# A change to a kernel

A Trainium2 kernel in Tile for eight cores. Each change is traced through the code before it is run; then its result is given, and at the end why.

## The inputs

From the reference program:

~~~python
kernel_name = 'mk_adj_preln_d2_adj_r2_e12f38'
~~~

The reference program's inputs, by name, type and shape, before any split over the cores:

~~~text
x: bfloat16 [10000, 128]
adj: bfloat16 [10000, 10000]
L0_gnn_item_feat: bfloat16 [10000, 128]
L0_gnn_W_item: bfloat16 [128, 128]
L0_gnn_b_item: bfloat16 [128]
L0_gnn_W_user: bfloat16 [128, 128]
L0_gnn_b_user: bfloat16 [128]
L1_gnn_gcn_w: bfloat16 [128, 128]
L1_gnn_gcn_b: bfloat16 [128]
L1_gnn_ln_g: bfloat16 [128]
L1_gnn_ln_b: bfloat16 [128]
L1_gnn_w_in: bfloat16 [128, 512]
L1_gnn_conv_w: bfloat16 [256, 4]
L1_gnn_conv_b: bfloat16 [256]
L1_gnn_w_xp: bfloat16 [256, 40]
L1_gnn_w_dt: bfloat16 [8, 256]
L1_gnn_b_dt: bfloat16 [256]
L1_gnn_A_log: bfloat16 [256, 16]
L1_gnn_D_skip: bfloat16 [256]
L1_gnn_w_out: bfloat16 [256, 128]
~~~

## The kernel

This version passes the check below.

~~~python
import numpy as np
import concourse.bass as bass
from concourse import mybir
BF = mybir.dt.bfloat16
F32 = mybir.dt.float32
ACT = mybir.ActivationFunctionType
ALU = mybir.AluOpType
GROUPS = [list(range(8))]
W = 1250
NCH = 10
START = [128 * k for k in range(9)] + [1122]
NSP = 28
EPS = 1e-5
PB = [(0, 448), (448, 448), (896, 354)]
CARRY = [7, 6, 3]
def input_shard_spec():
    c8 = ("core_a", "core_b", "hbm")
    return {"x": (c8, None), "L0_gnn_item_feat": (c8, None)}
def plan(nsp, h0=24.0, t_dma=12.0, lat=4.5):
    LD, TR, P1, P2 = 2.1, 1.78, 5.45, 1.07
    nb = 4 * NCH
    eng = {"PE": 12.0, "DVE": 14.0, "ACT": 14.0}
    done = {}
    out = []
    free = [(0.0, i) for i in range(nsp)]
    slot = {}
    ld_end = []
    dma = t_dma
    for b in range(4):
        dma += LD
        ld_end.append(dma)
    p2_left = [(i, m) for i in range(NCH) for m in range(5)]
    p2_cnt = [0] * NCH
    chains = {}
    nextb = 0
    nextp1 = 0
    pend = {"PE": [], "DVE": [], "ACT": []}
    CH = [("relu", "ACT", .3), ("xp", "PE", .2), ("st", "DVE", .3), ("rs", "ACT", .22), ("xc", "DVE", .27), ("mn", "ACT", .5)]
    GC = [("z2", "ACT", .3), ("g", "PE", .2), ("rr", "ACT", .3), ("stg", "DVE", .3), ("rsg", "ACT", .22), ("hn", "DVE", .2),
          ("tp", "PE", .1), ("ht", "ACT", .3)]
    XL = [("xs", "DVE", 3.4), ("xr", "ACT", .22), ("xn", "DVE", .1)] + [("xa%d" % k, "ACT", .6) for k in range(NCH)]
    def add(seq, idx, key, t):
        if idx < len(seq):
            nm, e, d = seq[idx]
            pend[e].append((t, nm, d, seq, idx, key))
        elif seq is CH:
            done["H1", key] = t + lat
        elif seq is XL:
            done["h0T"] = t
    add(XL, 0, 0, 22.0)
    while p2_left or any(pend.values()) or nextp1 < NCH:
        best = None
        for e in ("PE", "DVE", "ACT"):
            cand = []
            for it in pend[e]:
                cand.append((max(eng[e], it[0]), 0, it[0], ("p", it)))
            if e == "DVE" and nextb < nb:
                c, rb = divmod(nextb, 4)
                ok = True
                t = ld_end[nextb] + 2.0 if nextb < len(ld_end) else 1e9
                if rb == 0:
                    if len(free) >= 5:
                        t = max(t, sorted(free)[4][0])
                    else:
                        ok = False
                if ok:
                    cand.append((max(eng[e], t), 1, t, ("tr", c, rb)))
            if e == "PE":
                if nextp1 < NCH and ("tr", nextp1) in done:
                    t = max(done["tr", nextp1] + .2, h0)
                    cand.append((max(eng[e], t), 1, t, ("p1", nextp1)))
                for (i, m) in p2_left:
                    if ("p1", i) in done and ("H1", 2 * m) in done and ("H1", 2 * m + 1) in done:
                        t = max(done["H1", 2 * m], done["H1", 2 * m + 1], done["p1", i])
                        cand.append((max(eng[e], t), 2, (i, m), ("p2", i, m)))
            if cand:
                first = min(c[0] for c in cand)
                cand = [c for c in cand if c[0] <= first + 1e-9]
                cand.sort(key=lambda c: c[1])
                lo = [c for c in cand if c[1] == cand[0][1]]
                lo.sort(key=lambda c: c[2])
                pick = lo[0]
                if best is None or pick[0] < best[0]:
                    best = (pick[0], e, pick[3])
        t, e, job = best
        if job[0] == "p":
            it = job[1]
            pend[e].remove(it)
            eng[e] = t + it[2]
            out.append((t, it[1], it[5]))
            add(it[3], it[4] + 1, it[5], eng[e] + .3)
        elif job[0] == "tr":
            c, rb = job[1:]
            if rb == 0:
                free.sort()
                for m in range(5):
                    slot[c, m] = free.pop(0)[1]
            eng[e] = t + TR
            out.append((t, "tr", (c, rb)))
            nextb += 1
            if len(ld_end) < nb:
                dma = max(dma, eng[e]) + LD
                ld_end.append(dma)
            if rb == 3:
                done["tr", c] = eng[e]
        elif job[0] == "p1":
            c = job[1]
            eng[e] = t + P1
            out.append((t, "p1", c))
            done["p1", c] = eng[e]
            nextp1 += 1
            add(CH, 0, c, max(eng[e] + .2, done.get("h0T", 0)))
        else:
            i, m = job[1:]
            eng[e] = t + P2
            out.append((t, "p2", (i, m)))
            p2_left.remove((i, m))
            free.append((eng[e], slot[i, m]))
            p2_cnt[i] += 1
            if p2_cnt[i] == 5:
                add(GC, 0, i, eng[e] + .2)
    out.sort(key=lambda o: o[0])
    return out, slot
def kernel(tc, ins, outs):
    nc = tc.nc
    out = outs[0]
    adj = ins["adj"]
    pid = nc.partition_id()
    rowbase = nc.snap(pid * W)
    haloexpr = nc.s_assert_within(nc.snap((pid > 0) * (pid * W - 3)), 0, 8747)
    ident_d = nc.inline_tensor(np.eye(128, dtype=np.float32), name="ident_c")
    mk = np.zeros((8, 128, 16), np.float32)
    for c in range(8):
        mk[c, :, 0:8] = (np.arange(8) < c).astype(np.float32)[None, :]
        mk[c, :, 8] = 1.0 if c > 0 else 0.0
    mask_d = nc.inline_tensor(mk, name="mask_c")
    keep_cm = tc.sbuf_pool(name="keep", bufs=1, side="left")
    keep = keep_cm.__enter__()
    tp_cm = tc.sbuf_pool(name="tp", bufs=1, side="left", reuse_waits="tile")
    tpool = tp_cm.__enter__()
    st_cm = tc.sbuf_pool(name="st", bufs=1, side="right", reuse_waits="tile")
    stp = st_cm.__enter__()
    pm_cm = tc.psum_pool(name="pm", bufs=1, side="left")
    pm = pm_cm.__enter__()
    pa_cm = tc.psum_pool(name="pa", bufs=1, side="right", reuse_waits="tile")
    pa = pa_cm.__enter__()
    def misc(shape, dt, name):
        return pm.tile(shape, dt, name=name, tag="misc", bufs=3)
    def load(name, shape, ap, dt=BF, eng=None):
        t = keep.tile(shape, dt, name=name)
        (eng or nc.gpsimd).dma_start(t[:], ap)
        return t
    def chunked(t, src, eng):
        for two in range(2):
            sl = slice(64 * two, 64 * two + 64)
            eng.dma_start(t[sl, 0:9, :], src[0:1152, :].rearrange("(k m two) d -> two m k d", m=64, two=2)[two])
            eng.dma_start(t[sl, 9, :], src[1122:1250, :].rearrange("(m two) d -> two m d", two=2)[two])
    warm = keep.tile([128, 2], F32, name="warm")
    nc.vector.memset(warm[:, 0:1], 1.0)
    nc.scalar.activation(warm[:, 1:2], warm[:, 0:1], ACT.Abs_reciprocal_sqrt)
    identf = keep.tile([128, 128], F32, name="identf")
    nc.scalar.dma_start(identf[:], ident_d[:, :])
    item = stp.tile([128, NCH, 128], BF, name="item", tag="item")
    chunked(item, ins["L0_gnn_item_feat"], nc.sync)
    wi = load("wi", [128, 128], ins["L0_gnn_W_item"][:, :], eng=nc.scalar)
    bi = load("bi", [1, 128], ins["L0_gnn_b_item"][:].unsqueeze(0), eng=nc.scalar)
    xin = stp.tile([128, NCH, 128], BF, name="xin")
    wu = load("wu", [128, 128], ins["L0_gnn_W_user"][:, :], eng=nc.scalar)
    bu_b = load("bu_b", [128, 1], ins["L0_gnn_b_user"][:].rearrange("(p o) -> p o", o=1), eng=nc.scalar)
    bu = keep.tile([128, 1], F32, name="bu")
    nc.vector.tensor_copy(bu[:], bu_b[:])
    An = keep.tile([128, 2, 16], F32, name="An")
    def load_rows(raw, dst_r0, n, row):
        for a in range(4):
            nc.sync.dma_start(
                raw[32 * a + dst_r0: 32 * a + dst_r0 + n, :], adj[bass.ds(row, n), 2500 * a: 2500 * (a + 1)]
            )
    def load_block(c, rb):
        raw = stp.tile([128, 2500], BF, name="raw", tag="raw", bufs=4)
        r0 = START[c] + 32 * rb
        if c == 9 and rb == 0:
            load_rows(raw, 0, 3, haloexpr)
            load_rows(raw, 3, 29, rowbase + r0 + 3)
        else:
            load_rows(raw, 0, 32, rowbase + r0)
        return raw
    ident = keep.tile([128, 128], BF, name="ident")
    nc.vector.tensor_copy(ident[:], identf[:])
    ones = keep.tile([1, 512], BF, name="ones")
    nc.vector.memset(ones[:], 1.0)
    epst = keep.tile([128, 1], F32, name="epst")
    nc.vector.memset(epst[:], EPS)
    T = tpool.tile([128, NSP, 8, 128, 2], BF, name="T")
    H1 = tpool.tile([128, NCH, 2, 4, 128], BF, name="H1")
    H0 = stp.tile([128, NCH, 2, 4, 128], BF, name="H0")
    mine0 = stp.tile([128, NCH, 128], BF, name="mine0", tag="mine")
    x1 = keep.tile([128, NCH, 128], F32, name="x1")
    hT = keep.tile([128, 3 + W], BF, name="hT")
    p2 = [pa.tile([128, 4, 128], F32, name="p2_%d" % i) for i in range(3)]
    def transposed(src, name):
        ps = misc([128, 128], BF, name + "p")
        nc.tensor.transpose(ps[:], src, ident[:])
        return ps
    def rstd(mv, n, name):
        r = stp.tile([128, n], F32, name=name, tag="rstd%d" % n, bufs=3)
        nc.scalar.activation(r[:], mv, ACT.Abs_reciprocal_sqrt, bias=epst[:], scale=1.0)
        return r
    def stats(src, mv):
        st = stp.tile([128, 6], F32, name="bst", tag="bst", bufs=4)
        nc.vector.bn_stats(st[:], src)
        nc.vector.bn_aggr(mv, st[:])
    coll_cm = tc.collective(replica_groups=GROUPS, shared_outs=[H0[:], H1[:]], sems=NCH + 1)
    cc = coll_cm.__enter__()
    def send(dst, src, sem, pattern, **sizes):
        return cc.remote_dma_broadcast_einops(dst, src, remote_sem=sem, repeat=pattern, sizes=sizes or None)
    sched_cm = tc.manual_schedule(
        engines={mybir.EngineType.PE, mybir.EngineType.DVE, mybir.EngineType.Activation, mybir.EngineType.Pool}
    )
    sched_cm.__enter__()
    wiT = stp.tile([128, 128], BF, name="wiT")
    nc.vector.tensor_copy(wiT[:], transposed(wi[:], "wiT")[:])
    tot = 0
    for k0 in range(0, NCH, 4):
        n = min(4, NCH - k0)
        itp = misc([128, 4, 128], BF, "itp")
        itT = stp.tile([128, 4, 128], BF, name="itT", tag="itT", bufs=2)
        ps = misc([128, 4, 128], F32, "hps")
        for j in range(n):
            nc.tensor.transpose(itp[:, j, :], item[:, k0 + j, :], ident[:])
        nc.vector.tensor_copy(itT[:, 0:n, :], itp[:, 0:n, :])
        for j in range(n):
            nc.tensor.matmul(ps[:, j, :], itT[:, j, :], wiT[:], start=True, stop=False)
            nc.tensor.matmul(ps[:, j, :], ones[:, 0:128], bi[:], start=False, stop=True)
        nc.scalar.copy(mine0[:, k0:k0 + n, :], ps[:, 0:n, :])
        if k0 + n == NCH:
            nc.vector.memset(mine0[0:15, 9, :], 0.0)
            nc.vector.memset(mine0[64:79, 9, :], 0.0)
        for j in range(n):
            tot += send(H0[:, k0 + j].rearrange("p a b d -> p (a b) d"), mine0[:, k0 + j, :], cc.sems[NCH], "R (e q) d -> S (R q) e d", e=8, q=16)
    cc.wait_inc(cc.sems[NCH], tot, acquire=[H0[:]])
    mine1 = stp.tile([128, NCH, 128], BF, name="mine1", tag="mine")
    wuT = stp.tile([128, 128], BF, name="wuT")
    nc.vector.tensor_copy(wuT[:], transposed(wu[:], "wuT")[:])
    late = []
    def f32col(name, ap2d, shape, eng=None):
        raw = keep.tile(shape, BF, name=name + "_b")
        (eng or nc.gpsimd).dma_start(raw[:], ap2d)
        t = keep.tile(shape, F32, name=name)
        late.append((t, raw))
        return t
    mask = keep.tile([128, 16], F32, name="mask")
    nc.gpsimd.dma_start(mask[:], mask_d[bass.ds(pid, 1), :, :].rearrange("o p k -> (o p) k"))
    gw = load("gw", [128, 128], ins["L1_gnn_gcn_w"][:, :])
    gb = load("gb", [1, 128], ins["L1_gnn_gcn_b"][:].unsqueeze(0))
    lg = f32col("lg", ins["L1_gnn_ln_g"][:].rearrange("(p o) -> p o", o=1), [128, 1])
    lb = f32col("lb", ins["L1_gnn_ln_b"][:].rearrange("(p o) -> p o", o=1), [128, 1])
    cb = f32col("cb", ins["L1_gnn_conv_b"][:].rearrange("(s p) -> p s", p=128), [128, 2])
    bdt = f32col("bdt", ins["L1_gnn_b_dt"][:].rearrange("(s p) -> p s", p=128), [128, 2])
    Dk = f32col("Dk", ins["L1_gnn_D_skip"][:].rearrange("(s p) -> p s", p=128), [128, 2])
    Al = f32col("Al", ins["L1_gnn_A_log"][:, :].rearrange("(s p) n -> p s n", p=128), [128, 2, 16])
    w_in = load("w_in", [128, 512], ins["L1_gnn_w_in"][:, :])
    w_xp = load("w_xp", [128, 2, 40], ins["L1_gnn_w_xp"][:, :].rearrange("(s p) f -> p s f", p=128))
    w_dt = load("w_dt", [8, 256], ins["L1_gnn_w_dt"][:, :])
    w_out = load("w_out", [128, 2, 128], ins["L1_gnn_w_out"][:, :].rearrange("(s p) f -> p s f", p=128))
    cwb = stp.tile([128, 1024], BF, name="cwb")
    nc.gpsimd.dma_start(
        cwb[:], ins["L1_gnn_conv_w"][:, :].rearrange("c k -> (c k)").unsqueeze(0).to_broadcast([128, 1024])
    )
    wk = keep.tile([128, 4, 256], BF, name="wk")
    lbm = keep.tile([128, 2], F32, name="lbm")
    diagD = keep.tile([128, 2, 128], BF, name="diagD")
    def late_constants():
        for t, raw in late:
            nc.gpsimd.tensor_copy(t[:], raw[:])
        for k in range(4):
            nc.gpsimd.tensor_tensor(
                wk[:, k, :], w_in[:, 0:256], cwb[:].rearrange("p (c k) -> p k c", k=4)[:, k, :], op=ALU.mult
            )
        nc.gpsimd.tensor_tensor(lbm[:, 0:1], lg[:], mask[:, 8:9], op=ALU.mult)
        nc.gpsimd.tensor_tensor(lbm[:, 1:2], lb[:], mask[:, 8:9], op=ALU.mult)
        for s in range(2):
            nc.gpsimd.tensor_scalar(diagD[:, s, :], ident[:], Dk[:, s:s + 1], None, op0=ALU.mult)
        nc.scalar.activation(An[:], Al[:], ACT.Exp)
        nc.gpsimd.tensor_scalar(An[:], An[:], -1.0, None, op0=ALU.mult)
    order, slot = plan(NSP)
    st = {}
    mv0 = stp.tile([128, NCH, 2], F32, name="mv0")
    rs0 = stp.tile([128, NCH], F32, name="rs0")
    nm0 = stp.tile([128, NCH], F32, name="nm0")
    h0 = stp.tile([128, NCH, 128], BF, name="h0", tag="item")
    h0T = stp.tile([128, NCH, 128], BF, name="h0T")
    def do_xs(_):
        for k in range(NCH):
            stats(xin[:, k, :], mv0[:, k, :])
    def do_xr(_):
        nc.scalar.activation(rs0[:], mv0[:, :, 1], ACT.Abs_reciprocal_sqrt, bias=epst[:], scale=1.0)
    def do_xn(_):
        nc.vector.scalar_tensor_tensor(nm0[:], mv0[:, :, 0], -1.0, rs0[:], op0=ALU.mult, op1=ALU.mult)
    def do_xa(k):
        nc.scalar.activation(h0[:, k, :], xin[:, k, :], ACT.Relu, bias=nm0[:, k:k + 1], scale=rs0[:, k:k + 1])
        if k:
            do_xt(k - 1)
        if k == NCH - 1:
            do_xt(k)
    def do_xt(k):
        nc.scalar.copy(
            h0T[:, k, :].rearrange("p (m two) -> p two m", two=2),
            transposed(h0[:, k, :], "h0")[:].rearrange("p (two m) -> p two m", two=2),
        )
    raws = {}
    def do_tr(key):
        c, rb = key
        raw = raws.pop(key)
        nxt = 4 * c + rb + 4
        rf = raw[:].bitcast(F32).rearrange("p (R x) -> p R x", R=2)
        for m, j0, nt, s in [(0, 0, 8, 0), (1, 0, 8, 128), (2, 0, 8, 256), (3, 0, 8, 384), (4, 0, 4, 512), (4, 4, 4, 561)]:
            o = T[:, slot[c, m]].bitcast(F32).rearrange("p t i r -> p t (i r)")
            nc.vector.transpose(
                o[:, j0:j0 + nt, 32 * rb:32 * (rb + 1)],
                rf[:, :, s:s + 16 * nt].rearrange("p R (t q) -> p t R q", q=16),
            )
        if nxt < 4 * NCH:
            raws[divmod(nxt, 4)] = load_block(*divmod(nxt, 4))
    def do_p1(c):
        p1 = pa.tile([128, 128], F32, name="p1", tag="p1", bufs=2)
        for jc in range(NCH):
            for t in range(4):
                for par in range(2):
                    nc.tensor.matmul(
                        p1[:], H0[:, jc, par, t, :], T[:, slot[c, jc // 2], (jc % 2) * 4 + t, :, par],
                        start=(jc == 0 and t == 0 and par == 0), stop=False,
                    )
        st["p1", c] = p1
    def do_relu(c):
        p1 = st.pop(("p1", c))
        nc.tensor.matmul(p1[:], wuT[:], h0T[:, c, :], start=False, stop=True)
        rT = stp.tile([128, 128], BF, name="rT", tag="rT", bufs=2)
        nc.scalar.activation(
            rT[:].rearrange("p (two m) -> p m two", two=2), p1[:].rearrange("p (m two) -> p m two", two=2),
            ACT.Relu, bias=bu[:], scale=1.0,
        )
        st["rT", c] = rT
    def do_xp(c):
        xp = misc([128, 128], F32, "xp")
        nc.tensor.matmul(xp[:], st.pop(("rT", c))[:], ident[:], start=True, stop=False)
        nc.tensor.matmul(xp[:], ident[:], xin[:, c, :], start=False, stop=True)
        st["xp", c] = xp
    def do_st(c):
        mv = stp.tile([128, 2], F32, name="mv", tag="mv", bufs=4)
        stats(st["xp", c][:], mv[:])
        st["mv", c] = mv
    def do_rs(c):
        st["r", c] = rstd(st["mv", c][:, 1:2], 1, "rs1")
    def do_xc(c):
        xc = stp.tile([128, 128], F32, name="xc", tag="xc", bufs=2)
        nc.vector.tensor_scalar(xc[:], st["xp", c][:], st["mv", c][:, 0:1], 0.0, op0=ALU.subtract, op1=ALU.max)
        if c == 9:
            nc.vector.memset(xc[0:15, :], 0.0)
            nc.vector.memset(xc[64:79, :], 0.0)
        st["xc", c] = xc
    def do_mn(c):
        nc.scalar.activation(mine1[:, c, :], st["xc", c][:], ACT.Copy, scale=st["r", c][:])
        inc = send(H1[:, c].rearrange("p a b d -> p (a b) d"), mine1[:, c, :], cc.sems[c], "R (e q) d -> S (R q) e d", e=8, q=16)
        cc.wait_inc(cc.sems[c], inc, acquire=[H1[:, c]])
        nc.scalar.copy(x1[:, c, :], st["xp", c][:])
    def do_p2(key):
        ic, m = key
        sl = slot[ic, m]
        dst = p2[ic % 3][:, ic // 3, :]
        for jt in range(8):
            for par in range(2):
                nc.tensor.matmul(
                    dst, H1[:, 2 * m + jt // 4, par, jt % 4, :], T[:, sl, jt, :, par],
                    start=False, stop=(m == 4 and jt == 7 and par == 1), skip_group_check=True,
                )
    def do_z2(ic):
        z2 = stp.tile([128, 128], BF, name="z2", tag="z2", bufs=3)
        nc.scalar.copy(z2[:], p2[ic % 3][:, ic // 3, :])
        st["z2", ic] = z2
    def do_g(ic):
        g = misc([128, 128], F32, "g")
        nc.tensor.matmul(g[:], st["z2", ic][:], gw[:], start=True, stop=False)
        nc.tensor.matmul(g[:], ones[:, 0:128], gb[:], start=False, stop=True)
        st["g", ic] = g
    def do_rr(ic):
        rr = stp.tile([128, 128], F32, name="rr", tag="rr", bufs=3)
        nc.scalar.activation(rr[:], st["g", ic][:], ACT.Relu)
        st["rr", ic] = rr
    def do_stg(ic):
        mv = stp.tile([128, 2], F32, name="mvg", tag="mv", bufs=4)
        stats(st["rr", ic][:], mv[:])
        st["mvg", ic] = mv
    def do_rsg(ic):
        st["rg", ic] = rstd(st["mvg", ic][:, 1:2], 1, "rsg")
    def do_hn(ic):
        hn = stp.tile([128, 128], BF, name="hn", tag="hn", bufs=3)
        nc.vector.tensor_scalar(hn[:], st["rr", ic][:], st["mvg", ic][:, 0:1], st["rg", ic][:], op0=ALU.subtract, op1=ALU.mult)
        st["hn", ic] = hn
    def do_tp(ic):
        st["tp", ic] = transposed(st["hn", ic][:], "hn")
    def do_ht(ic):
        tp = st["tp", ic]
        lo = 0
        if ic == 9:
            nc.vector.tensor_scalar(hT[:, 0:3], tp[:, 0:3], lbm[:, 0:1], lbm[:, 1:2], op0=ALU.mult, op1=ALU.add)
            lo = 30
        r0 = 3 + START[ic]
        nc.scalar.activation(hT[:, r0 + lo:r0 + 128], tp[:, lo:128], ACT.Identity, bias=lb[:], scale=lg[:])
    for i in range(3):
        nc.vector.memset(p2[i][:], 0.0)
    steps = {k[3:]: f for k, f in list(locals().items()) if k.startswith("do_")}
    for b in range(4):
        raws[divmod(b, 4)] = load_block(*divmod(b, 4))
    chunked(xin, ins["x"], nc.scalar)
    lated = False
    for (_, nm, key) in order:
        if nm.startswith("xa"):
            do_xa(int(nm[2:]))
            continue
        steps[nm](key)
        if nm == "mn" and not lated:
            late_constants()
            lated = True
    sched_cm.__exit__(None, None, None)
    coll_cm.__exit__(None, None, None)
    pa_cm.__exit__(None, None, None)
    st_cm.__exit__(None, None, None)
    tp_cm.__exit__(None, None, None)
    pr_cm = tc.sbuf_pool(name="pr", bufs=1, side="right", reuse_waits="tile")
    pr = pr_cm.__enter__()
    sb_cm = tc.sbuf_pool(name="ph2", bufs=1, side="left", reuse_waits="tile")
    sb = sb_cm.__enter__()
    dr_cm = tc.tile_pool(name="dr", bufs=1, space=bass.MemoryType.DRAM)
    dr = dr_cm.__enter__()
    ps_cm = tc.psum_pool(name="ps", bufs=1, side="right", reuse_waits="tile")
    ps_ = ps_cm.__enter__()
    u = [pr.tile([128, W], BF, name="u%d" % s) for s in range(2)]
    sz = [pr.tile([128, W], BF, name="sz%d" % s) for s in range(2)]
    dt = [pr.tile([128, W], F32, name="dt%d" % s) for s in range(2)]
    S = [pr.tile([128, W], F32, name="S%d" % s) for s in range(2)]
    v = [pr.tile([128, W], BF, name="v%d" % s) for s in range(2)]
    dbc = pr.tile([40, W], BF, name="dbc")
    dbc_d = dr.tile([40, W], BF, name="dbc_d")
    onesf = pr.tile([128, 448], BF, name="onesf")
    nc.gpsimd.memset(onesf[:], 1.0)
    yp = ps_.tile([128, 2560], F32, name="yp")
    nc.vector.memset(yp[:, 1024:1536], 0.0)
    YT = [[(0, 512), (512, 512), (1024, 226)], [(0, 286), (286, 512), (798, 452)]]
    def mm():
        return misc([128, 512], F32, "mm")
    for (t0, n) in PB:
        for s in range(2):
            q = mm()
            for k in range(4):
                nc.tensor.matmul(q[:, 0:n], wk[:, k, s * 128:(s + 1) * 128], hT[:, t0 + k:t0 + k + n], start=(k == 0), stop=(k == 3))
            nc.scalar.activation(u[s][:, t0:t0 + n], q[:, 0:n], ACT.Silu, bias=cb[:, s:s + 1], scale=1.0)
        q = mm()
        for s in range(2):
            nc.tensor.matmul(q[0:40, 0:n], w_xp[:, s, :], u[s][:, t0:t0 + n], start=(s == 0), stop=(s == 1))
        nc.vector.tensor_copy(dbc[:, t0:t0 + n], q[0:40, 0:n])
        nc.sync.dma_start(dbc_d[:, t0:t0 + n], dbc[:, t0:t0 + n])
        for s in range(2):
            q = mm()
            nc.tensor.matmul(q[:, 0:n], w_in[:, 256 + s * 128:256 + (s + 1) * 128], hT[:, 3 + t0:3 + t0 + n], start=True, stop=True)
            nc.scalar.activation(sz[s][:, t0:t0 + n], q[:, 0:n], ACT.Silu)
        for s in range(2):
            q = mm()
            nc.tensor.matmul(q[:, 0:n], w_dt[:, s * 128:(s + 1) * 128], dbc[0:8, t0:t0 + n], start=True, stop=True)
            nc.scalar.activation(dt[s][:, t0:t0 + n], q[:, 0:n], ACT.Softplus, bias=bdt[:, s:s + 1], scale=1.0)
        for s in range(2):
            nc.vector.tensor_tensor(v[s][:, t0:t0 + n], dt[s][:, t0:t0 + n], u[s][:, t0:t0 + n], op=ALU.mult)
            nc.vector.tensor_tensor_scan(
                S[s][:, t0:t0 + n], onesf[:, 0:n], dt[s][:, t0:t0 + n],
                0.0 if t0 == 0 else S[s][:, t0 - 1:t0], op0=ALU.mult, op1=ALU.add,
            )
    for s in range(2):
        for (t0, n) in YT[s]:
            nc.tensor.matmul(
                yp[:, s * W + t0:s * W + t0 + n], diagD[:, s, :], u[s][:, t0:t0 + n],
                start=(n > 286), stop=False, skip_group_check=True,
            )
    def accum(s, lhsT, src, stop):
        for (t0, n) in YT[s]:
            nc.tensor.matmul(
                yp[:, s * W + t0:s * W + t0 + n], lhsT, src[:, t0:t0 + n],
                start=False, stop=stop, skip_group_check=True,
            )
    EC = {}
    st_all = [sb.tile([128, 8, 2 * g + 2], F32, name="st_all%d" % i) for i, g in enumerate(CARRY)]
    fa = sb.tile([128, NCH, 8, 128], BF, name="fa")
    coll_cm = tc.collective(
        replica_groups=GROUPS, shared_outs=[t[:] for t in st_all] + [fa[:]], sems=len(CARRY) + NCH
    )
    cc = coll_cm.__enter__()
    def carry(g, n0, GN):
        sa = st_all[g]
        hm = sb.tile([128, 2, GN, 8], F32, name="hm%d" % g)
        Pm = sb.tile([128, 2, GN, 8], F32, name="Pm%d" % g)
        Sm = sb.tile([128, 2, 8], F32, name="Sm%d" % g)
        hin = sb.tile([128, 2, GN, 8], F32, name="hin%d" % g)
        for s in range(2):
            nc.vector.tensor_tensor(Sm[:, s, :], sa[:, :, 2 * GN + s], mask[:, 0:8], op=ALU.mult)
            nc.vector.tensor_tensor(
                hm[:, s], sa[:, :, s * GN:(s + 1) * GN].rearrange("p k n -> p n k"),
                mask[:, 0:8].unsqueeze(1).to_broadcast([128, GN, 8]), op=ALU.mult,
            )
            nc.vector.tensor_tensor(
                Pm[:, s], Sm[:, s, :].unsqueeze(1).to_broadcast([128, GN, 8]),
                An[:, s, n0:n0 + GN].unsqueeze(2).to_broadcast([128, GN, 8]), op=ALU.mult,
            )
        nc.scalar.activation(Pm[:], Pm[:], ACT.Exp)
        nc.vector.memset(Pm[:, :, :, 0:1], 0.0)
        fl = "p s n k -> p (s n k)"
        nc.vector.tensor_tensor_scan(
            hin[:].rearrange(fl), Pm[:].rearrange(fl), hm[:].rearrange(fl), 0.0, op0=ALU.mult, op1=ALU.add
        )
        for j in range(GN):
            n_ = n0 + j
            for s in range(2):
                dg = sb.tile([128, 128], BF, name="dg", tag="dg", bufs=4)
                nc.vector.tensor_scalar(dg[:], ident[:], hin[:, s, j, 7:8], None, op0=ALU.mult)
                accum(s, dg[:], EC[n_, s], n_ == 15)
    waiting = None
    n_ = 0
    for g, GN in enumerate(CARRY):
        n0 = n_
        st_out = sb.tile([128, 2 * GN + 2], F32, name="st_out%d" % g)
        for s in range(2):
            nc.vector.tensor_copy(st_out[:, 2 * GN + s:2 * GN + s + 1], S[s][:, W - 1:W])
        for j in range(GN):
            Bb = sb.tile([128, W], BF, name="Bb", tag="Bb", bufs=2)
            nc.sync.dma_start(Bb[:], dbc_d[8 + n_:9 + n_, :].to_broadcast([128, W]))
            Cb = sb.tile([128, W], BF, name="Cb", tag="Cb", bufs=3)
            nc.sync.dma_start(Cb[:], dbc_d[24 + n_:25 + n_, :].to_broadcast([128, W]))
            for s in range(2):
                a = sb.tile([128, W], F32, name="a", tag="a", bufs=2)
                nc.scalar.activation(a[:], dt[s][:], ACT.Exp, scale=An[:, s, n_:n_ + 1])
                b = sb.tile([128, W], BF, name="b", tag="b", bufs=2)
                nc.vector.tensor_tensor(b[:], v[s][:], Bb[:], op=ALU.mult)
                h = sb.tile([128, W], BF, name="h", tag="h", bufs=2)
                nc.vector.tensor_tensor_scan(h[:], a[:], b[:], 0.0, op0=ALU.mult, op1=ALU.add)
                nc.gpsimd.tensor_copy(st_out[:, s * GN + j:s * GN + j + 1], h[:, W - 1:W])
                hc = sb.tile([128, W], BF, name="hc", tag="hc", bufs=3)
                nc.vector.tensor_tensor(hc[:], h[:], Cb[:], op=ALU.mult)
                accum(s, ident[:], hc, False)
                e = sb.tile([128, W], BF, name="e", tag="e", bufs=2)
                nc.scalar.activation(e[:], S[s][:], ACT.Exp, scale=An[:, s, n_:n_ + 1])
                ec = sb.tile([128, W], BF, name="ec", tag="ec%d_%d" % (n_, s), bufs=1)
                nc.gpsimd.tensor_tensor(ec[:], e[:], Cb[:], op=ALU.mult)
                EC[n_, s] = ec
            n_ += 1
            if waiting and j == 2:
                carry(*waiting)
                waiting = None
        inc = send(st_all[g][:], st_out[:], cc.sems[g], "R p f -> S p R f")
        cc.wait_inc(cc.sems[g], inc, acquire=[st_all[g][:]])
        if waiting:
            carry(*waiting)
        waiting = (g, n0, GN)
    carry(*waiting)
    ysb = [sb.tile([128, W], BF, name="ysb%d" % s, tag="ec0_%d" % s) for s in range(2)]
    for s in range(2):
        for (t0, n) in YT[s]:
            nc.vector.tensor_tensor(ysb[s][:, t0:t0 + n], yp[:, s * W + t0:s * W + t0 + n], sz[s][:, t0:t0 + n], op=ALU.mult)
    for c in range(NCH):
        o = mm()
        for two in range(2):
            for s in range(2):
                nc.tensor.matmul(
                    o[64 * two:64 * two + 64, 0:128],
                    ysb[s][:, START[c]:START[c] + 128].rearrange("p (m two) -> p two m", two=2)[:, two, :],
                    w_out[:, s, :], start=(s == 0), stop=(s == 1),
                )
        fo = sb.tile([128, 128], BF, name="fo%d" % c)
        nc.vector.tensor_tensor(fo[:], o[:, 0:128], x1[:, c, :], op=ALU.add)
        sem = cc.sems[len(CARRY) + c]
        inc = send(fa[:, c], fo[:], sem, "R p f -> S p R f")
        cc.wait_inc(sem, inc, acquire=[fa[:, c]])
    for c in range(NCH):
        lo = 15 if c == 9 else 0
        dst = out[:, :].rearrange("(R w) d -> w R d", R=8)[START[c]:START[c] + 128].rearrange("(m two) R d -> two m R d", two=2)
        for two in range(2):
            nc.sync.dma_start(dst[two, lo:64], fa[64 * two + lo:64 * two + 64, c])
    coll_cm.__exit__(None, None, None)
    ps_cm.__exit__(None, None, None)
    dr_cm.__exit__(None, None, None)
    sb_cm.__exit__(None, None, None)
    pr_cm.__exit__(None, None, None)
    pm_cm.__exit__(None, None, None)
    keep_cm.__exit__(None, None, None)
~~~

## The check

Each version is built for the chip and then run in the instruction-level simulator with its race detector on. The run must end, and the outputs must be finite and agree with the reference within bounds. A version can fail by a data race, a semaphore race, a deadlock, NaN or inf, wrong values, a read of memory that it has not written, or a refusal by the build. The simulator fills memory that was never written with NaN and refuses most reads of bytes that still belong to an earlier tile. Tile gives a tile its slot at its first write; tiles of one tag take their slots in the order in which the code first writes them, while other ready work may be reordered; a deadlock over slots is found when the kernel is built.

## Change 1, to the kernel above

~~~diff
--- before.py
+++ after.py
@@ -16,10 +16,10 @@
 def input_shard_spec():
     c8 = ("core_a", "core_b", "hbm")
     return {"x": (c8, None), "L0_gnn_item_feat": (c8, None)}
-def plan(nsp, h0=24.0, t_dma=12.0, lat=4.5):
+def plan(nsp, h0=27.0, t_dma=19.0, lat=4.5):
     LD, TR, P1, P2 = 2.1, 1.78, 5.45, 1.07
     nb = 4 * NCH
-    eng = {"PE": 12.0, "DVE": 14.0, "ACT": 14.0}
+    eng = {"PE": 22.0, "DVE": 21.0, "ACT": 22.0}
     done = {}
     out = []
     free = [(0.0, i) for i in range(nsp)]
@@ -38,7 +38,7 @@
     CH = [("relu", "ACT", .3), ("xp", "PE", .2), ("st", "DVE", .3), ("rs", "ACT", .22), ("xc", "DVE", .27), ("mn", "ACT", .5)]
     GC = [("z2", "ACT", .3), ("g", "PE", .2), ("rr", "ACT", .3), ("stg", "DVE", .3), ("rsg", "ACT", .22), ("hn", "DVE", .2),
           ("tp", "PE", .1), ("ht", "ACT", .3)]
-    XL = [("xs", "DVE", 3.4), ("xr", "ACT", .22), ("xn", "DVE", .1)] + [("xa%d" % k, "ACT", .6) for k in range(NCH)]
+    XL = [("xs", "DVE", 3.4), ("xr", "ACT", .22), ("xn", "DVE", .1), ("xa", "ACT", 4.0), ("xt", "PE", 1.2), ("xd", "ACT", 1.8)]
     def add(seq, idx, key, t):
         if idx < len(seq):
             nm, e, d = seq[idx]
@@ -47,7 +47,8 @@
             done["H1", key] = t + lat
         elif seq is XL:
             done["h0T"] = t
-    add(XL, 0, 0, 22.0)
+            pend["ACT"] = [(max(t, q[0]) if q[0] < 1e6 else t,) + q[1:] for q in pend["ACT"]]
+    add(XL, 0, 0, t_dma + 4 * LD + 4.0)
     while p2_left or any(pend.values()) or nextp1 < NCH:
         best = None
         for e in ("PE", "DVE", "ACT"):
@@ -109,7 +110,7 @@
             out.append((t, "p1", c))
             done["p1", c] = eng[e]
             nextp1 += 1
-            add(CH, 0, c, max(eng[e] + .2, done.get("h0T", 0)))
+            add(CH, 0, c, max(eng[e] + .2, done.get("h0T", 1e6)))
         else:
             i, m = job[1:]
             eng[e] = t + P2
@@ -197,6 +198,8 @@
     x1 = keep.tile([128, NCH, 128], F32, name="x1")
     hT = keep.tile([128, 3 + W], BF, name="hT")
     p2 = [pa.tile([128, 4, 128], F32, name="p2_%d" % i) for i in range(3)]
+    for i in range(3):
+        nc.vector.memset(p2[i][:], 0.0)
     def transposed(src, name):
         ps = misc([128, 128], BF, name + "p")
         nc.tensor.transpose(ps[:], src, ident[:])
@@ -242,30 +245,33 @@
     wuT = stp.tile([128, 128], BF, name="wuT")
     nc.vector.tensor_copy(wuT[:], transposed(wu[:], "wuT")[:])
     late = []
-    def f32col(name, ap2d, shape, eng=None):
+    defer = []
+    def later(name, shape, ap):
+        t = keep.tile(shape, BF, name=name)
+        defer.append((t[:], ap))
+        return t
+    def f32col(name, ap2d, shape):
         raw = keep.tile(shape, BF, name=name + "_b")
-        (eng or nc.gpsimd).dma_start(raw[:], ap2d)
+        defer.append((raw[:], ap2d))
         t = keep.tile(shape, F32, name=name)
         late.append((t, raw))
         return t
     mask = keep.tile([128, 16], F32, name="mask")
-    nc.gpsimd.dma_start(mask[:], mask_d[bass.ds(pid, 1), :, :].rearrange("o p k -> (o p) k"))
-    gw = load("gw", [128, 128], ins["L1_gnn_gcn_w"][:, :])
-    gb = load("gb", [1, 128], ins["L1_gnn_gcn_b"][:].unsqueeze(0))
+    defer.append((mask[:], mask_d[bass.ds(pid, 1), :, :].rearrange("o p k -> (o p) k")))
+    gw = later("gw", [128, 128], ins["L1_gnn_gcn_w"][:, :])
+    gb = later("gb", [1, 128], ins["L1_gnn_gcn_b"][:].unsqueeze(0))
     lg = f32col("lg", ins["L1_gnn_ln_g"][:].rearrange("(p o) -> p o", o=1), [128, 1])
     lb = f32col("lb", ins["L1_gnn_ln_b"][:].rearrange("(p o) -> p o", o=1), [128, 1])
     cb = f32col("cb", ins["L1_gnn_conv_b"][:].rearrange("(s p) -> p s", p=128), [128, 2])
     bdt = f32col("bdt", ins["L1_gnn_b_dt"][:].rearrange("(s p) -> p s", p=128), [128, 2])
     Dk = f32col("Dk", ins["L1_gnn_D_skip"][:].rearrange("(s p) -> p s", p=128), [128, 2])
     Al = f32col("Al", ins["L1_gnn_A_log"][:, :].rearrange("(s p) n -> p s n", p=128), [128, 2, 16])
-    w_in = load("w_in", [128, 512], ins["L1_gnn_w_in"][:, :])
-    w_xp = load("w_xp", [128, 2, 40], ins["L1_gnn_w_xp"][:, :].rearrange("(s p) f -> p s f", p=128))
-    w_dt = load("w_dt", [8, 256], ins["L1_gnn_w_dt"][:, :])
-    w_out = load("w_out", [128, 2, 128], ins["L1_gnn_w_out"][:, :].rearrange("(s p) f -> p s f", p=128))
+    w_in = later("w_in", [128, 512], ins["L1_gnn_w_in"][:, :])
+    w_xp = later("w_xp", [128, 2, 40], ins["L1_gnn_w_xp"][:, :].rearrange("(s p) f -> p s f", p=128))
+    w_dt = later("w_dt", [8, 256], ins["L1_gnn_w_dt"][:, :])
+    w_out = later("w_out", [128, 2, 128], ins["L1_gnn_w_out"][:, :].rearrange("(s p) f -> p s f", p=128))
     cwb = stp.tile([128, 1024], BF, name="cwb")
-    nc.gpsimd.dma_start(
-        cwb[:], ins["L1_gnn_conv_w"][:, :].rearrange("c k -> (c k)").unsqueeze(0).to_broadcast([128, 1024])
-    )
+    defer.append((cwb[:], ins["L1_gnn_conv_w"][:, :].rearrange("c k -> (c k)").unsqueeze(0).to_broadcast([128, 1024])))
     wk = keep.tile([128, 4, 256], BF, name="wk")
     lbm = keep.tile([128, 2], F32, name="lbm")
     diagD = keep.tile([128, 2, 128], BF, name="diagD")
@@ -296,17 +302,22 @@
         nc.scalar.activation(rs0[:], mv0[:, :, 1], ACT.Abs_reciprocal_sqrt, bias=epst[:], scale=1.0)
     def do_xn(_):
         nc.vector.scalar_tensor_tensor(nm0[:], mv0[:, :, 0], -1.0, rs0[:], op0=ALU.mult, op1=ALU.mult)
-    def do_xa(k):
-        nc.scalar.activation(h0[:, k, :], xin[:, k, :], ACT.Relu, bias=nm0[:, k:k + 1], scale=rs0[:, k:k + 1])
-        if k:
-            do_xt(k - 1)
-        if k == NCH - 1:
-            do_xt(k)
-    def do_xt(k):
-        nc.scalar.copy(
-            h0T[:, k, :].rearrange("p (m two) -> p two m", two=2),
-            transposed(h0[:, k, :], "h0")[:].rearrange("p (two m) -> p two m", two=2),
-        )
+    def do_xa(_):
+        for k in range(NCH):
+            nc.scalar.activation(h0[:, k, :], xin[:, k, :], ACT.Relu, bias=nm0[:, k:k + 1], scale=rs0[:, k:k + 1])
+    def do_xt(_):
+        st["xt"] = []
+        for k0 in range(0, NCH, 5):
+            tp = misc([128, 5, 128], BF, "h0p")
+            for k in range(5):
+                nc.tensor.transpose(tp[:, k, :], h0[:, k0 + k, :], ident[:])
+            st["xt"].append(tp)
+    def do_xd(_):
+        for i, tp in enumerate(st["xt"]):
+            nc.scalar.copy(
+                h0T[:, 5 * i:5 * i + 5, :].rearrange("p k (m two) -> p k two m", two=2),
+                tp[:].rearrange("p k (two m) -> p k two m", two=2),
+            )
     raws = {}
     def do_tr(key):
         c, rb = key
@@ -406,21 +417,17 @@
             lo = 30
         r0 = 3 + START[ic]
         nc.scalar.activation(hT[:, r0 + lo:r0 + 128], tp[:, lo:128], ACT.Identity, bias=lb[:], scale=lg[:])
-    for i in range(3):
-        nc.vector.memset(p2[i][:], 0.0)
     steps = {k[3:]: f for k, f in list(locals().items()) if k.startswith("do_")}
     for b in range(4):
         raws[divmod(b, 4)] = load_block(*divmod(b, 4))
-    chunked(xin, ins["x"], nc.scalar)
-    lated = False
+    chunked(xin, ins["x"], nc.sync)
     for (_, nm, key) in order:
-        if nm.startswith("xa"):
-            do_xa(int(nm[2:]))
-            continue
         steps[nm](key)
-        if nm == "mn" and not lated:
+        if (nm, key) == ("mn", 0):
+            for dst, src in defer:
+                nc.gpsimd.dma_start(dst, src)
+        if (nm, key) == ("mn", 2):
             late_constants()
-            lated = True
     sched_cm.__exit__(None, None, None)
     coll_cm.__exit__(None, None, None)
     pa_cm.__exit__(None, None, None)
~~~

### Trace

1. Hunks in order.
 - `plan`: new `h0`, `t_dma`, `eng` start times. `XL` gets single `xa`, `xt` (PE), `xd` (ACT) jobs. Relus waiting on h0T sit at `1e6` and are rewritten when XL ends.
 - `p2` memsets move ahead of the collective and the manual schedule; three PSUM banks.
 - Pool-queue constant loads become entries of `defer`; `f32col` loses `eng`; new `later`.
 - `do_xa`/`do_xt`/`do_xd`: all ten h0 chunks, two `misc` tiles `[128,5,128]` BF.
 - `xin` load goes from `nc.scalar` to `nc.sync`.
 - Deferred DMAs are issued at `("mn",0)`, `late_constants` at `("mn",2)`.

2. Planner, first trips. `ld_end` = 21.1, 23.2, 25.3, 27.4. DVE: tr0 23.1–24.88, tr1 25.2–26.98, tr2 27.3–29.08, tr3 29.4–31.18. XL starts at 19+8.4+4 = 31.4 and tr4 could start at 31.5, so xs runs 31.4–34.8. Then tr4 34.8–36.58, xr 35.1–35.32, xn 36.58–36.68, xa 36.98–40.98. xt is ready at 41.28.

3. PE: p1(0) starts at 31.38 and ends at 36.83; xt 41.28–42.48. tr7 ends at 42.02, so p1(1) runs 42.48–47.93. xd 42.78–44.58, which sets h0T to 44.88. The pending relus become 44.88, giving relu(0) 44.88 and relu(1) 45.18.

4. `p1` has `bufs=2`, and each p1 tile stays open until its relu, whose closing matmul is itself on PE. Would p1(2) be traced before relu(0), locking PE in a cycle? tr8 starts at 42.02, and tr11 waits for data until 46.98 and for DVE until 47.36, ending at 49.14. So p1(2) cannot start before 49.34, and relu(0) at 44.88 precedes it by over 4 µs. relu(1) at 45.18 does too. Later p1 starts are at least 5.45 apart while relu follows the end of p1 by .2, so p1(c+2) stays behind relu(c). No cycle.

5. Is relu(1), placed at 45.18 in the plan while p1(1) is planned to end at 47.93, wrong? `out` is sorted by start: p1(1) at 42.48 comes before 45.18. `st.pop(("p1", c))` finds its tile, and `start=False, stop=True` follows the accumulation in PE order. Only the estimate is optimistic. Only chunks 0 and 1 are rewritten; chunk 2 is added after `done["h0T"]` exists.

6. Can the planner pick an item at `1e6` or fail to end? XL always has one finite item pending until h0T, and the earliest start wins. The conditional in `(max(t, q[0]) if q[0] < 1e6 else t,)` is one tuple element. Slot supply: five chunks use 25 of 28, and H1 0..3 then allows p2 with m = 0, 1 for i = 0..4, freeing ten slots. That lets chunks 5 and 6 in, and so on; these counts do not depend on the new times. A reused slot has tr at or after the p2 end, so the trace order is read, then write.

7. `misc`, `bufs=3`. The tiles before xt are the `hps`, `itp` and `wuTp` kind, read by ACT or DVE work traced earlier. h0p A and B take two slots, xp(0) the third, xp(1) needs A and xp(2) needs B. A and B are read by xd, which is traced at 42.78 before any relu or xp. xp(3) needs xp(0), read by mn(0), while p1(2) and p1(3) lie between. g and tp tiles need `p2_cnt == 5`, hence H1 8 and 9, hence every mn traced 4.5 earlier; they do not mix with xp tiles. Of the `misc` tiles, their readers rr and ht read only their own. For them PE spends 1.07+.2+.1 per chunk against ACT's 1.12, so ACT does not fall three tiles behind.

8. Other rings: `rT` 2 (relu 0 and 1, then relu(2) after about 54.8, with xp(0) from 47.93), `xc` 2, `rstd1` 3, `mv` 4. At most chunks 0 and 1 are close together, so two entries suffice.

9. New PSUM shape: 5·128·2 = 1280 bytes, inside one 2 KiB bank. Banks: p2 3 + p1 2 + misc 3 = 8. The transposes have even unit-step runs starting at 256-byte multiples, so each element lands at its own address, as the Trainium skill's PSUM page requires. They clear the bank's bits but nothing accumulates there.

10. `do_xd`: output `p k two m` is [128,5,2,64], input `p k (two m)` split the same way. That is three free dims, dim 0 untouched. Element mapping per k equals the removed copy's. ScalarE may read bf16 from PSUM at any element-aligned address. h0T chunks 0–4 come from tile 0, 5–9 from tile 1: `h0[:, k0 + k, :]` with k0 = 0, 5.

11. p2 zeros: `pa` tiles with their own tags, one bank each, and every matmul on them is `start=False`. Engine writes leave the bits alone, but zero is right with a bit set or clear, by the same page. The memset precedes all p2 matmuls in the trace, and the tile dependency orders it.

12. Deferred bytes. Readers of mask, `*_b`, w_in and cwb: `late_constants` at mn(2), traced after the DMAs at mn(0), and for mask and w_in also code after the schedule. gw and gb: do_g, after all mn. w_xp, w_dt and w_out: after the schedule. lb, lg and lbm: do_ht, after mn(2), and for lb and lg also `late_constants` itself, after their copies. Each has its writer first under its own name. wu, bu, wi and bi keep their ACT-queue loads. Raw tiles of every `f32col` enter `defer`. The AP for mask uses `pid`, which nothing rewrites.

13. Does Pool close a cycle? ACT's `Exp` into An waits for Pool's copy of Al, behind sends 0..2. Those need mn(0..2), all ahead of that Exp on ACT. Whichever engine serves `wait_inc`, it waits for sends every core reaches by the same order. That closes.

14. xin on SP: its DMAs are traced after raw loads 0..3, which take the four free `raw` slots, and before raw load 4, which waits for tr0. DVE needs xin only at xs, after tr3. Loads 4..7 need only tr0..3, so xs does not stall behind a load that needs it. Load 8 needs tr4, but xin is ready and earlier in trace.

15. h0 shares tag `item`; item's last reader is a transpose before the mine0 sends, and xa is traced later. mine1 reuses `mine` after mine0's sends as before.

16. No fault found. The riskiest change is holding p1(0) and p1(1) open on two slots until h0T is ready; p1(2) at no earlier than 49.34 against relu(0) at 44.88 closes it. The version should pass.

Verdict before the run: it passes the check (chance of passing: 86 in 100).

### Result

The version passed the check.

## Why change 1 passed

A near version read memory that it had not written, or went out of bounds:

~~~text
concourse.bass_interp.WorkerFailure: Worker process crashed during simulation: 1 (exit code 1), 2 (exit code 1), 3 (exit code 1), 4 (exit code 1), 5 (exit code 1), 6 (exit code 1), 7 (exit code 1), 8 (exit code 1)
Worker 1 raised RuntimeError: Attempt to read data for sbuf tensor h0T_320 (id: 58) accessed memory that's uninitialized
(The other workers' errors are in this exception's `raised`, and on stderr.)
~~~

From that version to this one:

~~~diff
--- before.py
+++ after.py
@@ -48,4 +48,5 @@
         elif seq is XL:
             done["h0T"] = t
+            pend["ACT"] = [(max(t, q[0]) if q[0] < 1e6 else t,) + q[1:] for q in pend["ACT"]]
     add(XL, 0, 0, t_dma + 4 * LD + 4.0)
     while p2_left or any(pend.values()) or nextp1 < NCH:
@@ -110,5 +111,5 @@
             done["p1", c] = eng[e]
             nextp1 += 1
-            add(CH, 0, c, max(eng[e] + .2, done.get("h0T", 0)))
+            add(CH, 0, c, max(eng[e] + .2, done.get("h0T", 1e6)))
         else:
             i, m = job[1:]
~~~

The place most likely to break is `do_relu`, whose matmul reads `h0T[:, c, :]`. Those bytes are now written only in `do_xd`, for all ten chunks. Trace order decides the case: a read traced before its writer gets no dependency on it. That rule comes from the code and the message.

By recount, `p1(0)` ends at 36.83, `xa` holds ACT from 36.98 to 40.98, and `xd` cannot start before 42.78. With `done.get("h0T", 0)`, `relu(0)` is ready at 37.03 and starts at 40.98, ahead of `xd`. The near version's message names uninitialized `h0T_320`, which fits this read; it does not print the instruction.

Here `done.get("h0T", 1e6)` parks relus 0 and 1. When XL ends, the `pend["ACT"]` rewrite releases them at 44.88, so both are traced after `xd`. Without the rewrite they would stay at 1e6, behind later work (not run).

The passing kernel also used the default 0. There `relu(0)` falls at about 33.66, before XL ends, but `do_xa(1)` had already called `do_xt(0)`, so the one chunk it reads was written.

On a chip. No chip run of this version is shown, and a pass in the simulator leaves that open.

The trace in hindsight. The forecast was right. Step 3 decided it, by placing `xd` at 42.78–44.58 and `relu(0)` at 44.88; step 6 supported it, showing that 1e6 items are never picked early. Both recount correctly. The trace never stated the h0T read-before-write as the risk, and step 16 ranked the two open `p1` slots highest instead. No step's conclusion is false. Step 13's "Whichever engine serves `wait_inc`" was a guess: by default that call executes nothing and holds no engine. Step 15 misplaces the last reader of `item`: the transposes for `k0 = 8` are traced after the first eight `mine0` sends, though still before `xa`, so the reuse of the tag holds. The pass settles the build doubts over the `p1` and `misc` slots and the deferred loads in the simulator only.

To carry over. When per-chunk writes are merged into one later job and a planner fixes trace order, check that each reader's ready time has a default that holds it until that job is placed, and that something then releases it.
